# A change to a kernel

A Trainium2 kernel in raw Bass. Each change is traced through the code before it is run; then its result is given, and at the end why.

## The inputs

From the reference program:

~~~python
kernel_name = 'mk_xattn_ffn_d2_seqx_r8_28faa9'
~~~

The reference program's inputs, by name, type and shape:

~~~text
x: float32 [4, 512, 128]
ctx_1024: float32 [4, 77, 128]
mask_BxSxS2_ik0: int32 [4, 512, 77]
L0_xattn_fm_w: float32 [8, 8]
L0_xattn_fm_b: float32 [8]
L0_xattn_fc_w: float32 [128, 256]
L0_xattn_fc_b: float32 [128]
L0_ffn_gate_W: float32 [128, 8]
L0_ffn_W1: float32 [8, 128, 64]
L0_ffn_b1: float32 [8, 64]
L0_ffn_W2: float32 [8, 64, 128]
L0_ffn_b2: float32 [8, 128]
L0_ffn_Ws1: float32 [128, 64]
L0_ffn_bs1: float32 [64]
L0_ffn_Ws2: float32 [64, 128]
L0_ffn_bs2: float32 [128]
L0_ffn_route_scale: float32 []
L1_xattn_Wq: float32 [128, 128]
L1_xattn_bq: float32 [128]
L1_xattn_Wk: float32 [128, 128]
L1_xattn_bk: float32 [128]
L1_xattn_Wv: float32 [128, 128]
L1_xattn_bv: float32 [128]
L1_xattn_Wo: float32 [128, 128]
L1_xattn_bo: float32 [128]
L1_ffn_gate_w: float32 [8, 128]
L1_ffn_gate_up_w: float32 [8, 1024, 128]
L1_ffn_down_w: float32 [8, 128, 512]
~~~

## The kernel

This version passes the check below. Parts that the changes do not touch are left out, as marked.

~~~python
from contextlib import ExitStack
import concourse.bass as bass
from concourse import mybir
F32 = mybir.dt.float32
F32R = mybir.dt.float32r
BF16 = mybir.dt.bfloat16
I32 = mybir.dt.int32
ALU = mybir.AluOpType
ACT = mybir.ActivationFunctionType
AX = mybir.AxisListType
P = 128
NB, SEQ, D = 4, 512, 128
NI = SEQ // P
KEYS = 77
HEADS, HD, FD = 16, 8, 16
HH = HEADS // 2
HK = HH * KEYS
NC = -(-HK // P)
E0, H0 = 8, 64
E1, F1 = 8, 512
EPS = 1e-5
BIG = 3.0e38
SCALE = float(D) ** -0.5
def chunk_rows(c):
    return min(P, HK - c * P)
def chunk_heads(c):
    first = c * P // KEYS
    last = (c * P + chunk_rows(c) - 1) // KEYS
    return first, last + 1
def two_layer_kernel(nc, A, out):
    with ExitStack() as ctx:
        def sem(name):
            return ctx.enter_context(nc.semaphore(name))
        def sb(name, shape, dt=F32, at=ctx):
            return at.enter_context(nc.sbuf_tensor(name, shape, dt))
        ps = ctx.enter_context(nc.psum_tensor("ps", [P, 8, 512], F32))
        bank = [ps[:, i, :] for i in range(8)]
        x = sb("x", [P, NB, NI, D])
        xb = sb("xb", [P, NB, NI, D])
        xn = sb("xn", [P, NB, NI, D])
        xnT = sb("xnT", [P, NB, SEQ])
# ... lines 42 to 44 left out
        ident = sb("ident", [P, P])
        identb = sb("identb", [P, P], BF16)
        identr = sb("identr", [P, P], F32R)
        neghalf = sb("neghalf", [P, NI])
# ... lines 49 to 63 left out
        mask_i = sb("mask_i", [P, NB, NI * KEYS], I32)
# ... lines 65 to 68 left out
        iota8 = sb("iota8", [P, NI, E0])
        sel = sb("sel", [3 * HEADS, 2, NC * P], BF16)
        selG = sb("selG", [3 * E0, 4, P], BF16)
        selGt = sb("selGt", [3 * E0, 3, 4 * P], BF16)
        r_s = sb("r_s", [P, 2, NI, E0])
        r_a = sb("r_a", [P, 2, NI, E0])
        r_b = sb("r_b", [P, 2, NI, E0])
        r_o1 = sb("r_o1", [P, 2, NI, E0])
        r_o2 = sb("r_o2", [P, 2, NI, E0])
        r_m = sb("r_m", [P, 2, 6, NI])
        gate = sb("gate", [P, NB, NI, E0])
        l0 = ExitStack()
        ctx_tok = sb("ctx_tok", [KEYS, NB, D], at=l0)
        ctxT = sb("ctxT", [P, NB * KEYS], at=l0)
# ... lines 83 to 85 left out
        KT = sb("KT", [P, NB * KEYS], at=l0)
        VT = sb("VT", [P, NB * KEYS], at=l0)
# ... lines 88 to 103 left out
        nm = sb("nm", [P, 2, NI, 3, HEADS], BF16, at=l0)
        nmr = sb("nmr", [P, 2, NI, HEADS], at=l0)
        nmT = sb("nmT", [3 * HEADS, 2, SEQ], BF16, at=l0)
        early = ExitStack()
        kf = sb("kf", [P, 2, NB * KEYS], at=early)
        kfhi = sb("kfhi", [P, 2, NB * KEYS], F32R, at=early)
        kflo = sb("kflo", [P, 2, NB * KEYS], F32R, at=early)
# ... lines 111 to 115 left out
        on = sb("on", [P, NI, HEADS * FD], at=l0)
        onT = sb("onT", [P, NI, 2, P], at=l0)
        l0.close()
        hraw = sb("hraw", [P, 2, SEQ])
        hg = sb("hg", [P, 2, 4, SEQ])
        hs = sb("hs", [H0, 2, SEQ])
        g3 = sb("g3", [P, NB, NI, 3, E0], BF16)
        g3r = sb("g3r", [P, NB, NI, E0])
        gT3 = sb("gT3", [3 * E0, NB, SEQ], BF16)
        sc = sb("sc", [P, 2, NI, KEYS])
        scm = sb("scm", [P, 2, NI])
        pr = sb("pr", [P, 2, NI, KEYS])
        prT = sb("prT", [KEYS, 2, SEQ])
        srec = sb("srec", [P, 2, NI])
        upn = sb("upn", [P, E1, 8, D])
        dnn = sb("dnn", [P, E1, F1])
        upT = sb("upT", [P, E1, 2 * F1])
        dnT = sb("dnT", [P, E1, 4, D])
        gl = hraw
        hT = hg
        n_ld = [0]
        def load_sem(name):
            return sem("ld_" + name)
        ld_x = [load_sem(f"x{b}") for b in range(NB)]
        ld_ctx, ld_fm, ld_w, ld_small, ld_mask = (load_sem(n) for n in ("ctx", "fm", "w", "small", "mask"))
        ld_up = [load_sem(f"up{e}") for e in range(E1)]
        ld_dn = [load_sem(f"dn{e}") for e in range(E1)]
        stored = sem("stored")
        pool_ident, pool_const, pool_mask, pool_ind, pool_kb = (sem("pool_" + n) for n in ("ident", "const", "mask", "ind", "kb"))
# ... lines 145 to 150 left out
        dve_mv, dve_xn, pe_xT, xT_ready = sem("dve_mv"), sem("dve_xn"), sem("pe_xT"), sem("act_xT")
# ... lines 152 to 155 left out
        dve_x = sem("dve_x")
        pe_lg, act_lg, dve_g, pe_gT, dve_gT, pe_G, pe_h, act_h, dve_hg, pe_y = (
            sem(n) for n in ("pe_lg", "act_lg", "dve_g", "pe_gT", "dve_gT", "pe_G", "pe_h", "act_h", "dve_hg", "pe_y"))
        pe_s1, dve_s1, act_s1, pe_pT, act_pT, pe_o1 = (sem(n) for n in ("pe_s1", "dve_s1", "act_s1", "pe_pT", "act_pT", "pe_o1"))
        pe_upT, act_upT, dve_upT = sem("pe_upT"), sem("act_upT"), sem("dve_upT")
        pe_gu, act_gl, dve_hT, pe_dn, dve_acc = (sem(n) for n in ("pe_gu", "act_gl", "dve_hT", "pe_dn", "dve_acc"))
        x_dram = A["x"].rearrange("b (p i) d -> b p (i d)", i=NI)
        out_dram = out.rearrange("b (p i) d -> b p (i d)", i=NI)
        mask_dram = A["mask_BxSxS2_ik0"].rearrange("b (p i) k -> b p (i k)", i=NI)
        def row(name):
            return A[name].rearrange("(a n) -> a n", a=1)
        def col(name):
            return A[name].rearrange("(n a) -> n a", a=1)
        def everywhere(name, n=P):
            return A[name].partition_broadcast(n)
        block = ctx.enter_context(nc.Block())
        N_SMALL = 14
        N_FM = 2
        N_W = 9
        @block.sync
        def _(sp):
            sp.dma_start(ctx_tok[:, :, :], A["ctx_1024"].rearrange("b k d -> k b d")).then_inc(ld_ctx, 16)
            sp.dma_start(fm[:, 0:HD], A["L0_xattn_fm_w"]).then_inc(ld_fm, 16)
            sp.dma_start(fm[:, HD:HD + 1], col("L0_xattn_fm_b")).then_inc(ld_fm, 16)
            for b in range(NB):
                sp.dma_start(x[:, b, :, :].rearrange("p i d -> p (i d)"), x_dram[b]).then_inc(ld_x[b], 16)
            for n, name in enumerate(("Wq", "Wk", "Wv", "Wo")):
                sp.dma_start(wnat[:, n, :], A["L1_xattn_" + name]).then_inc(ld_w, 16)
            for n, name in enumerate(("bq", "bk", "bv")):
                sp.dma_start(bqkv[:, n:n + 1], col("L1_xattn_" + name)).then_inc(ld_w, 16)
            sp.dma_start(fcn[:, :, :], A["L0_xattn_fc_w"].rearrange("n (a f) -> n a f", a=2)).then_inc(ld_w, 16)
            sp.dma_start(gate1n[:, :], A["L1_ffn_gate_w"]).then_inc(ld_w, 16)
# ... lines 188 to 197 left out
            for t in range(3):
                sp.dma_start(b2[E0 * t:E0 * t + E0, :], A["L0_ffn_b2"]).then_inc(ld_small, 16)
            sp.dma_start(route_scale[:, :], A["L0_ffn_route_scale"].partition_broadcast(P)).then_inc(ld_small, 16)
            for b in range(NB):
                sp.dma_start(mask_i[:, b, :], mask_dram[b]).then_inc(ld_mask, 16)
            sp.wait_ge(pe_fc, NB)
            sp.wait_ge(dve_on, NB * NI)
            sp.wait_ge(act_onT, NB * NI)
            for e in range(E1):
                sp.dma_start(upn[:, e, :, :], A["L1_ffn_gate_up_w"][e].rearrange("(c f) h -> f c h", f=P)).then_inc(ld_up[e], 16)
                sp.dma_start(dnn[:, e, :], A["L1_ffn_down_w"][e]).then_inc(ld_dn[e], 16)
            for b in range(NB):
                sp.wait_ge(dve_acc, NI * ((E1 - 1) * NB + b + 1))
                sp.dma_start(out_dram[b], x[:, b, :, :].rearrange("p i d -> p (i d)")).then_inc(stored, 16)
            sp.wait_ge(stored, 16 * NB)
        def wide(ap, *shape):
            return ap.to_broadcast(list(shape))
        @block.gpsimd
        def _(g):
            link = [0]
            def ordered(ins):
                link[0] += 1
                ins.then_inc(pool_const, 1)
                g.wait_ge(pool_const, link[0])
# ... lines 222 to 226 left out
            def layernorm_rstd(k):
                for b in range(NB):
                    g.wait_ge(dve_mv, k * NB + b + 1)
                    ordered(g.tensor_scalar(rstd[:, b, :], mv[:, b, :, 1], EPS, None, ALU.add))
                    g.tensor_tensor(rstd[:, b, :], rstd[:, b, :], neghalf[:, :], ALU.pow).then_inc(pool_rstd, 1)
# ... lines 232 to 290 left out
            layernorm_rstd(2)
            add_bias(2)
            layernorm_rstd(3)
        @block.vector
        def _(v):
            link = [0]
            def step(ins):
                link[0] += 1
                ins.then_inc(dve_link, 1)
            def settle():
                v.wait_ge(dve_link, link[0])
# ... lines 302 to 311 left out
            def layernorm_apply(k, b):
                v.wait_ge(pool_rstd, k * NB + b + 1)
                for i in range(NI):
                    v.tensor_scalar(xn[:, b, i, :], x[:, b, i, :], mv[:, b, i, 0:1], rstd[:, b, i:i + 1],
                                    ALU.subtract, ALU.mult).then_inc(dve_xn, 1)
            def route(b, scores, sem_done):
                s, a, t = r_s[:, b % 2], r_a[:, b % 2], r_b[:, b % 2]
                o1, o2, m = r_o1[:, b % 2], r_o2[:, b % 2], r_m[:, b % 2]
                def w(i):
                    return wide(m[:, i, :].unsqueeze(2), P, NI, E0)
                def first_best(src, best, onehot, i):
                    step(v.tensor_reduce(m[:, i, :], src, AX.X, ALU.max))
                    settle()
                    step(v.tensor_tensor(t, src, w(i), ALU.is_equal))
                    settle()
                    step(v.tensor_tensor(t, t, iota8[:, :, :], ALU.mult))
                    settle()
                    step(v.tensor_reduce(m[:, i + 1, :], t, AX.X, ALU.max))
                    settle()
                    step(v.tensor_tensor(onehot, t, w(i + 1), ALU.is_equal))
                    settle()
                first_best(s, None, o1, 0)
                step(v.scalar_tensor_tensor(out=a, in0=o1, scalar=-BIG, in1=s, op0=ALU.mult, op1=ALU.add))
                settle()
                first_best(a, None, o2, 2)
                step(v.tensor_tensor(m[:, 4, :], m[:, 0, :], m[:, 2, :], ALU.add))
                settle()
                step(v.reciprocal(m[:, 5, :], m[:, 4, :]))
                settle()
                step(v.tensor_tensor(m[:, 0, :], m[:, 0, :], m[:, 5, :], ALU.mult))
                step(v.tensor_tensor(m[:, 2, :], m[:, 2, :], m[:, 5, :], ALU.mult))
                settle()
                step(v.tensor_tensor(o1, o1, w(0), ALU.mult))
                step(v.tensor_tensor(o2, o2, w(2), ALU.mult))
                settle()
            v.wait_ge(ld_fm, 16 * N_FM)
            v.tensor_copy(fmrep[:, :, :], wide(fm[:, 0:HD].unsqueeze(1), HD, HEADS, HD)).then_inc(dve_c, 1)
            v.wait_ge(pe_ctxT, 1)
            v.tensor_copy(ctxT[:, :], bank[0][:, 0:NB * KEYS]).then_inc(dve_ctxT, 1)
# ... lines 351 to 443 left out
            for b in range(NB):
# ... lines 445 to 450 left out
                step(v.tensor_scalar(s, s, route_scale[:, 0:1], None, ALU.mult))
                settle()
                route(b, s, None)
                o1, o2, r = r_o1[:, b % 2], r_o2[:, b % 2], g3r[:, b]
                step(v.tensor_tensor(r, o1, o2, ALU.add))
                settle()
                step(v.tensor_copy(g3[:, b, :, 0, :], r))
# ... lines 458 to 482 left out
                    layernorm_apply(2, b - 2)
            layernorm_apply(2, NB - 1)
            for b in range(NB):
                v.wait_ge(pe_s1, b + 1)
                if b >= 2:
                    v.wait_ge(act_s1, b - 1)
                s = sc[:, b % 2]
                step(v.tensor_tensor(s, bank[4 + b % 2][:, 0:NI * KEYS].rearrange("p (i k) -> p i k", i=NI),
# ... lines 491 to 515 left out
            for b in range(NB):
# ... lines 517 to 520 left out
                settle()
                v.tensor_tensor(t, lg, wide(m[:, 0, :].unsqueeze(2), P, NI, E1), ALU.subtract).then_inc(dve_g, 1)
                v.wait_ge(act_lg, NB + b + 1)
                route(b, s, None)
                step(v.tensor_tensor(gate[:, b], r_o1[:, b % 2], r_o2[:, b % 2], ALU.add))
                settle()
            for n in range(E1 * NB + 1):
                if n < E1 * NB:
                    for c in range(4):
                        j = 4 * n + c
                        v.wait_ge(act_gl, j + 1)
                        if n >= 2 and c == 0:
                            v.wait_ge(pe_dn, n - 1)
                        v.tensor_tensor(hT[:, n % 2, c, :], gl[:, j % 2, :], bank[2 + j % 2], ALU.mult).then_inc(dve_hT, 1)
                if n >= 1:
                    e, b = divmod(n - 1, NB)
                    v.wait_ge(pe_dn, n)
                    if n > NB:
                        v.wait_ge(dve_acc, (n - NB) * NI)
                    for i in range(NI):
                        v.scalar_tensor_tensor(out=x[:, b, i, :], in0=bank[4 + (n - 1) % 2][:, i * D:(i + 1) * D],
                                               scalar=gate[:, b, i, e:e + 1], in1=x[:, b, i, :],
                                               op0=ALU.mult, op1=ALU.add).then_inc(dve_acc, 1)
        @block.scalar
        def _(s):
            def copy_xT(k, b, src):
                s.wait_ge(pe_xT, k * NB + b + 1)
                s.activation(xnT[:, b, :], src, ACT.Copy).then_inc(xT_ready, 1)
# ... lines 549 to 594 left out
            for b in range(NB):
                for c in range(5):
# ... lines 597 to 603 left out
                    else:
                        if b >= 2:
                            s.wait_ge(pe_y, b - 1)
                        s.activation(hs[:, b % 2, :], bank[1 + n % 2][0:H0, :], ACT.Gelu, bias=bs1[:, 0:1]).then_inc(act_h, 1)
            for b in range(NB):
                copy_xT(2, b, bank[b])
            for b in range(NB):
                s.wait_ge(dve_s1, b + 1)
                if b >= 2:
                    s.wait_ge(pe_pT, b - 1)
                s.activation(pr[:, b % 2], sc[:, b % 2], ACT.Exp, scale=-SCALE).then_inc(act_s1, 1)
            for b in range(NB):
                s.wait_ge(pe_pT, b + 1)
                if b >= 2:
                    s.wait_ge(pe_o1, 2 * (b - 1))
# ... lines 619 to 621 left out
            for b in range(NB):
                s.wait_ge(dve_g, NB + b + 1)
                s.activation(r_s[:, b % 2], r_a[:, b % 2], ACT.Exp).then_inc(act_lg, 1)
            for e in range(E1):
                for c in range(3):
                    n = 3 * e + c
                    s.wait_ge(pe_upT, n + 1)
                    dst = upT[:, e, c * 512:(c + 1) * 512] if c < 2 else dnT[:, e, :, :].rearrange("p c d -> p (c d)")
                    s.activation(dst, bank[n % 2], ACT.Copy).then_inc(act_upT, 1)
            for n in range(E1 * NB * 4):
                s.wait_ge(pe_gu, n + 1)
                if n >= 2:
                    s.wait_ge(dve_hT, n - 1)
                s.activation(gl[:, n % 2, :], bank[n % 2], ACT.Gelu).then_inc(act_gl, 1)
        @block.tensor
        def _(pe):
            def mm(out_, lhsT, rhs, start=True, stop=True):
                return pe.matmul(out_, lhsT, rhs, start=start, stop=stop, skip_group_check=True)
            def transpose_xn(k, b, dst):
                for i in range(NI):
                    pe.wait_ge(dve_xn, (k * NB + b) * NI + i + 1)
                    ins = pe.transpose(dst[:, i * P:(i + 1) * P], xn[:, b, i, :], ident[:, :])
                ins.then_inc(pe_xT, 1)
# ... lines 645 to 795 left out
            for b in range(NB + 1):
# ... lines 797 to 819 left out
                if b >= 1:
# ... lines 821 to 833 left out
                    ins.then_inc(pe_y, 1)
            pe.wait_ge(dve_x, 2 * NB)
            for b in range(NB):
                transpose_xn(2, b, bank[b])
            for b in range(NB):
                pe.wait_ge(xT_ready, 2 * NB + b + 1)
                if b >= 2:
                    pe.wait_ge(dve_s1, b - 1)
                for i in range(NI):
                    o = bank[4 + b % 2][:, i * KEYS:(i + 1) * KEYS]
                    mm(o, xnT[:, b, i * P:(i + 1) * P], keyA[:, b * KEYS:(b + 1) * KEYS], True, False)
                    ins = mm(o, ones_row[:, :], keyc[:, b * KEYS:(b + 1) * KEYS], False, True)
                ins.then_inc(pe_s1, 1)
            for b in range(NB + 1):
                if b < NB:
                    pe.wait_ge(act_s1, b + 1)
                    if b >= 2:
                        pe.wait_ge(act_pT, b - 1)
                    for i in range(NI):
                        ins = pe.transpose(bank[b % 2][0:KEYS, i * P:(i + 1) * P], pr[:, b % 2, i, :], ident[:, :])
                    ins.then_inc(pe_pT, 1)
                if b >= 1:
                    p = b - 1
# ... lines 857 to 871 left out
                for i in range(NI):
                    ins = mm(bank[4 + b][:, i * E1:(i + 1) * E1], xnT[:, b, i * P:(i + 1) * P], gate1[:, :])
                ins.then_inc(pe_lg, 1)
            for e in range(E1):
                pe.wait_ge(ld_up[e], 16)
                pe.wait_ge(ld_dn[e], 16)
                for c in range(3):
                    n = 3 * e + c
                    if n >= 2:
                        pe.wait_ge(act_upT, n - 1)
                    for j in range(4):
                        src = upn[:, e, 4 * c + j, :] if c < 2 else dnn[:, e, j * P:(j + 1) * P]
                        ins = pe.transpose(bank[n % 2][:, j * P:(j + 1) * P], src, ident[:, :])
                    ins.then_inc(pe_upT, 1)
            pe.wait_ge(act_upT, 3 * E1)
            for n in range(E1 * NB + 1):
                if n < E1 * NB:
                    e, b = divmod(n, NB)
                    for c in range(4):
                        j = 4 * n + c
                        if j >= 2:
                            pe.wait_ge(dve_hT, j - 1)
                        mm(bank[j % 2], upT[:, e, c * P:(c + 1) * P], xnT[:, b, :])
                        mm(bank[2 + j % 2], upT[:, e, F1 + c * P:F1 + (c + 1) * P], xnT[:, b, :]).then_inc(pe_gu, 1)
                if n >= 1:
                    e, b = divmod(n - 1, NB)
                    pe.wait_ge(dve_hT, 4 * n)
                    if n >= 3:
                        pe.wait_ge(dve_acc, (n - 2) * NI)
                    elif n == 1:
                        pe.wait_ge(act_lg, 2 * NB)
                    for i in range(NI):
                        for c in range(4):
                            ins = mm(bank[4 + (n - 1) % 2][:, i * D:(i + 1) * D],
                                     hT[:, (n - 1) % 2, c, i * P:(i + 1) * P], dnT[:, e, c, :], c == 0, c == 3)
                    ins.then_inc(pe_dn, 1)
_INS = ["x", "ctx_1024", "mask_BxSxS2_ik0", "L0_xattn_fm_w", "L0_xattn_fm_b", "L0_xattn_fc_w", "L0_xattn_fc_b",
        "L0_ffn_gate_W", "L0_ffn_W1", "L0_ffn_b1", "L0_ffn_W2", "L0_ffn_b2", "L0_ffn_Ws1", "L0_ffn_bs1", "L0_ffn_Ws2",
        "L0_ffn_bs2", "L0_ffn_route_scale", "L1_xattn_Wq", "L1_xattn_bq", "L1_xattn_Wk", "L1_xattn_bk", "L1_xattn_Wv",
        "L1_xattn_bv", "L1_xattn_Wo", "L1_xattn_bo", "L1_ffn_gate_w", "L1_ffn_gate_up_w", "L1_ffn_down_w"]
def kernel(**inputs):
# ... lines 913 to 918 left out
    for name in _INS:
# ... lines 920 to 923 left out
        aps[name] = nc.dram_tensor(f"in_{name}_dram", a.shape, _mybir.dt.from_np(a.dtype), kind="ExternalInput").ap()
    out = nc.dram_tensor("out_0_dram", (NB, SEQ, D), F32, kind="ExternalOutput").ap()
# ... lines 926 to 929 left out
~~~

## The check

Each version is built for the chip and then run in the instruction-level simulator with its race detector on. The run must end, and the outputs must be finite and agree with the reference within bounds. A version can fail by a data race, a semaphore race, a deadlock, NaN or inf, wrong values, a read of memory that it has not written, or a refusal by the build. The simulator fills memory that was never written with NaN and refuses most reads of bytes that still belong to an earlier tile.

## Change 1, to the kernel above

~~~diff
--- before.py
+++ after.py
@@ -18,6 +18,11 @@
 NC = -(-HK // P)
 E0, H0 = 8, 64
 E1, F1 = 8, 512
+WR = 3
+NT = NB * NI
+CH = 2
+ROWS = NT * P
+NBLK = CH * NT + E1 - 1
 EPS = 1e-5
 BIG = 3.0e38
 SCALE = float(D) ** -0.5
@@ -76,7 +81,6 @@
         r_o1 = sb("r_o1", [P, 2, NI, E0])
         r_o2 = sb("r_o2", [P, 2, NI, E0])
         r_m = sb("r_m", [P, 2, 6, NI])
-        gate = sb("gate", [P, NB, NI, E0])
         l0 = ExitStack()
         ctx_tok = sb("ctx_tok", [KEYS, NB, D], at=l0)
         ctxT = sb("ctxT", [P, NB * KEYS], at=l0)
@@ -116,23 +120,72 @@
         on = sb("on", [P, NI, HEADS * FD], at=l0)
         onT = sb("onT", [P, NI, 2, P], at=l0)
         l0.close()
-        hraw = sb("hraw", [P, 2, SEQ])
-        hg = sb("hg", [P, 2, 4, SEQ])
-        hs = sb("hs", [H0, 2, SEQ])
-        g3 = sb("g3", [P, NB, NI, 3, E0], BF16)
-        g3r = sb("g3r", [P, NB, NI, E0])
-        gT3 = sb("gT3", [3 * E0, NB, SEQ], BF16)
         sc = sb("sc", [P, 2, NI, KEYS])
         scm = sb("scm", [P, 2, NI])
         pr = sb("pr", [P, 2, NI, KEYS])
         prT = sb("prT", [KEYS, 2, SEQ])
         srec = sb("srec", [P, 2, NI])
-        upn = sb("upn", [P, E1, 8, D])
-        dnn = sb("dnn", [P, E1, F1])
-        upT = sb("upT", [P, E1, 2 * F1])
-        dnT = sb("dnT", [P, E1, 4, D])
-        gl = hraw
-        hT = hg
+        upn = sb("upn", [P, WR, 8, D])
+        dnn = sb("dnn", [P, WR, F1])
+        uphi = sb("uphi", [P, E1 * 2 * F1], F32R)
+        uplo = sb("uplo", [P, E1 * 2 * F1], F32R)
+        dnT = sb("dnT", [P, E1 * F1])
+        onehot = sb("onehot", [P, CH, NT, E1])
+        wgt = sb("wgt", [P, CH, NT])
+        cnt = sb("cnt", [P, NT + 1, E1], BF16)
+        lower = sb("lower", [P, P], BF16)
+        onesb = sb("onesb", [P, P], BF16)
+        before = sb("before", [P, E1, E1])
+        iota_n = sb("iota_n", [P, E1, NT])
+        iota_k = sb("iota_k", [P, NBLK])
+        iota_r = sb("iota_r", [P, P], BF16)
+        tile_q = sb("tile_q", [P, CH * NT], BF16)
+        p_one = sb("p_one", [P, 1])
+        pad_row = sb("pad_row", [P, 1])
+        m_n = sb("m_n", [P, E1])
+        m_cmp = sb("m_cmp", [P, E1, NT])
+        m_nb = sb("m_nb", [P, E1])
+        m_bb = sb("m_bb", [P, E1])
+        m_ce = sb("m_ce", [P, E1])
+        m_lt = sb("m_lt", [P, E1, E1])
+        m_at = sb("m_at", [P, NT, E1])
+        m_pos = sb("m_pos", [P, CH * NT])
+        m_posi = sb("m_posi", [P, 3, CH * NT], I32)
+        m_posf = sb("m_posf", [P, 2, CH * NT])
+        m_pe = sb("m_pe", [P, CH, NT, E1])
+        m_k = sb("m_k", [1, NBLK, E1])
+        m_kf = sb("m_kf", [1, NBLK])
+        blk_e = sb("blk_e", [1, NBLK], I32)
+        inv = sb("inv", [P, 2, NBLK])
+        row_f = sb("row_f", [P, 3, NBLK])
+        src_row = sb("src_row", [P, NBLK], I32)
+        dst_row = sb("dst_row", [P, NBLK], I32)
+        gidx = sb("gidx", [P, 2], I32)
+        sidx = sb("sidx", [P, 2], I32)
+        carrier = sb("carrier", [P, 1])
+        mlp = ExitStack()
+        hraw = sb("hraw", [P, 2, SEQ], at=mlp)
+        hg = sb("hg", [P, 2, 4, SEQ], at=mlp)
+        hs = sb("hs", [H0, 2, SEQ], at=mlp)
+        g3 = sb("g3", [P, NB, NI, 3, E0], BF16, at=mlp)
+        g3r = sb("g3r", [P, NB, NI, E0], at=mlp)
+        gT3 = sb("gT3", [3 * E0, NB, SEQ], BF16, at=mlp)
+        mlp.close()
+        slots = ExitStack()
+        r_hot = sb("r_hot", [P, CH * NT, P], BF16, at=slots)
+        b_hot = sb("b_hot", [P, CH * NT, NBLK], BF16, at=slots)
+        b_val = sb("b_val", [P, CH * NT, 2, NBLK], BF16, at=slots)
+        slots.close()
+        yc = sb("yc", [P, 2, CH, NI, D])
+        gl = sb("gl", [P, 2, F1])
+        hh = sb("hh", [P, 2, F1])
+        hhT = sb("hhT", [P, 2, 4, P])
+        xg = sb("xg", [P, 2, D])
+        xghi = sb("xghi", [P, 2, P], F32R)
+        xglo = sb("xglo", [P, 2, P], F32R)
+        yb = sb("yb", [P, 2, D])
+        xn_dram = nc.dram_tensor("xn_dram", (ROWS, D), F32, kind="Internal").ap()
+        y_dram = nc.dram_tensor("y_dram", (CH * ROWS + P, D), F32, kind="Internal").ap()
         n_ld = [0]
         def load_sem(name):
             return sem("ld_" + name)
@@ -158,10 +211,18 @@
             sem(n) for n in ("pe_lg", "act_lg", "dve_g", "pe_gT", "dve_gT", "pe_G", "pe_h", "act_h", "dve_hg", "pe_y"))
         pe_s1, dve_s1, act_s1, pe_pT, act_pT, pe_o1 = (sem(n) for n in ("pe_s1", "dve_s1", "act_s1", "pe_pT", "act_pT", "pe_o1"))
         pe_upT, act_upT, dve_upT = sem("pe_upT"), sem("act_upT"), sem("dve_upT")
-        pe_gu, act_gl, dve_hT, pe_dn, dve_acc = (sem(n) for n in ("pe_gu", "act_gl", "dve_hT", "pe_dn", "dve_acc"))
-        x_dram = A["x"].rearrange("b (p i) d -> b p (i d)", i=NI)
-        out_dram = out.rearrange("b (p i) d -> b p (i d)", i=NI)
-        mask_dram = A["mask_BxSxS2_ik0"].rearrange("b (p i) k -> b p (i k)", i=NI)
+        dve_cnt, pe_rank, dve_hot, pe_inv, dve_idx = (sem(n) for n in ("dve_cnt", "pe_rank", "dve_hot", "pe_inv", "dve_idx"))
+        pe_xg, dve_xg, pe_up, act_gl, dve_h, pe_hT, act_hT, pe_y1, dve_y1 = (
+            sem(n) for n in ("pe_xg", "dve_xg", "pe_up", "act_gl", "dve_h", "pe_hT", "act_hT", "pe_y1", "dve_y1"))
+        xn_stored = sem("xn_stored")
+        gathered = [sem("gathered0"), sem("gathered1")]
+        scattered = [sem("scattered0"), sem("scattered1")]
+        y_loaded = [sem(f"y_loaded{b}") for b in range(NB)]
+        dve_out = sem("dve_out")
+        pool_gidx, pool_sidx = sem("pool_gidx"), sem("pool_sidx")
+        x_dram = A["x"].rearrange("b (i p) d -> b p i d", p=P)
+        out_dram = out.rearrange("b (i p) d -> b p i d", p=P)
+        mask_dram = A["mask_BxSxS2_ik0"].rearrange("b (i p) k -> b p i k", p=P)
         def row(name):
             return A[name].rearrange("(a n) -> a n", a=1)
         def col(name):
@@ -178,7 +239,7 @@
             sp.dma_start(fm[:, 0:HD], A["L0_xattn_fm_w"]).then_inc(ld_fm, 16)
             sp.dma_start(fm[:, HD:HD + 1], col("L0_xattn_fm_b")).then_inc(ld_fm, 16)
             for b in range(NB):
-                sp.dma_start(x[:, b, :, :].rearrange("p i d -> p (i d)"), x_dram[b]).then_inc(ld_x[b], 16)
+                sp.dma_start(x[:, b, :, :], x_dram[b]).then_inc(ld_x[b], 16)
             for n, name in enumerate(("Wq", "Wk", "Wv", "Wo")):
                 sp.dma_start(wnat[:, n, :], A["L1_xattn_" + name]).then_inc(ld_w, 16)
             for n, name in enumerate(("bq", "bk", "bv")):
@@ -199,16 +260,30 @@
                 sp.dma_start(b2[E0 * t:E0 * t + E0, :], A["L0_ffn_b2"]).then_inc(ld_small, 16)
             sp.dma_start(route_scale[:, :], A["L0_ffn_route_scale"].partition_broadcast(P)).then_inc(ld_small, 16)
             for b in range(NB):
-                sp.dma_start(mask_i[:, b, :], mask_dram[b]).then_inc(ld_mask, 16)
+                sp.dma_start(mask_i[:, b, :].rearrange("p (i k) -> p i k", i=NI), mask_dram[b]).then_inc(ld_mask, 16)
             sp.wait_ge(pe_fc, NB)
             sp.wait_ge(dve_on, NB * NI)
             sp.wait_ge(act_onT, NB * NI)
             for e in range(E1):
-                sp.dma_start(upn[:, e, :, :], A["L1_ffn_gate_up_w"][e].rearrange("(c f) h -> f c h", f=P)).then_inc(ld_up[e], 16)
-                sp.dma_start(dnn[:, e, :], A["L1_ffn_down_w"][e]).then_inc(ld_dn[e], 16)
-            for b in range(NB):
-                sp.wait_ge(dve_acc, NI * ((E1 - 1) * NB + b + 1))
-                sp.dma_start(out_dram[b], x[:, b, :, :].rearrange("p i d -> p (i d)")).then_inc(stored, 16)
+                if e >= WR:
+                    sp.wait_ge(pe_upT, 3 * (e - WR + 1))
+                sp.dma_start(upn[:, e % WR, :, :], A["L1_ffn_gate_up_w"][e].rearrange("(c f) h -> f c h", f=P)).then_inc(ld_up[e], 16)
+                sp.dma_start(dnn[:, e % WR, :], A["L1_ffn_down_w"][e]).then_inc(ld_dn[e], 16)
+            for b in range(NB):
+                sp.wait_ge(dve_xn, (3 * NB + b + 1) * NI)
+                sp.dma_start(xn_dram[b * SEQ:(b + 1) * SEQ, :].rearrange("(i p) d -> p i d", p=P), xn[:, b, :, :]).then_inc(xn_stored, 16)
+            for s in range(2):
+                sp.wait_ge(scattered[s], 16 * ((NBLK - s + 1) // 2))
+            for b in range(NB):
+                if b >= 2:
+                    sp.wait_ge(dve_out, b - 1)
+                for c in range(CH):
+                    sp.dma_start(yc[:, b % 2, c, :, :],
+                                 y_dram[c * ROWS + b * SEQ:c * ROWS + (b + 1) * SEQ, :].rearrange("(i p) d -> p i d", p=P))\
+                        .then_inc(y_loaded[b], 16)
+            for b in range(NB):
+                sp.wait_ge(dve_out, b + 1)
+                sp.dma_start(out_dram[b], x[:, b, :, :]).then_inc(stored, 16)
             sp.wait_ge(stored, 16 * NB)
         def wide(ap, *shape):
             return ap.to_broadcast(list(shape))
@@ -291,6 +366,55 @@
             layernorm_rstd(2)
             add_bias(2)
             layernorm_rstd(3)
+            def const(t, value=None, **iota):
+                if value is not None:
+                    ordered(g.memset(t, value))
+                else:
+                    ordered(g.iota(t, allow_small_or_imprecise_dtypes=True, **iota))
+            const(lower[:, :], 1.0)
+            ordered(g.affine_select(out=lower[:, :], in_=lower[:, :], compare_op=ALU.is_gt, fill=0.0, base=0,
+                                    pattern=[[1, P]], channel_multiplier=-1))
+            const(onesb[:, :], 1.0)
+            const(cnt[:, NT, :], 0.0)
+            const(before[:, :, :], 1.0)
+            ordered(g.affine_select(out=before[:, :, :], in_=before[:, :, :], compare_op=ALU.is_gt, fill=0.0, base=0,
+                                    pattern=[[1, E1], [-1, E1]], channel_multiplier=0))
+            const(iota_n[:, :, :], pattern=[[0, E1], [P, NT]], base=0, channel_multiplier=0)
+            const(iota_k[:, :], pattern=[[1, NBLK]], base=0, channel_multiplier=0)
+            const(iota_r[:, :], pattern=[[1, P]], base=0, channel_multiplier=0)
+            const(tile_q[:, :], pattern=[[1, CH * NT]], base=0, channel_multiplier=0)
+            const(p_one[:, :], pattern=[[0, 1]], base=1, channel_multiplier=1)
+            const(pad_row[:, :], pattern=[[0, 1]], base=CH * ROWS + 1, channel_multiplier=1)
+            g.memset(gidx[:, :], 0).then_inc(pool_mask, 1)
+            def gather(k, s):
+                g.tensor_copy(gidx[:, s:s + 1], src_row[:, bass.ds(k, 1)]).then_inc(pool_gidx, 1)
+                g.wait_ge(pool_gidx, k + 1)
+                g.tensor_copy(carrier[:, :], neghalf[:, 0:1])
+                g.indirect_dma_start(xg[:, s, :], None, xn_dram, bass.IndirectOffsetOnAxis(ap=gidx[:, s:s + 1], axis=0))\
+                    .then_inc(gathered[s], 16)
+            def scatter(k, s):
+                g.wait_ge(dve_y1, k + 1)
+                g.tensor_copy(sidx[:, s:s + 1], dst_row[:, bass.ds(k, 1)]).then_inc(pool_sidx, 1)
+                g.wait_ge(pool_sidx, k + 1)
+                g.tensor_copy(carrier[:, :], neghalf[:, 0:1])
+                g.indirect_dma_start(y_dram, bass.IndirectOffsetOnAxis(ap=sidx[:, s:s + 1], axis=0), yb[:, s, :], None)\
+                    .then_inc(scattered[s], 16)
+            g.wait_ge(dve_idx, 1)
+            g.wait_ge(xn_stored, 16 * NB)
+            for k in range(2):
+                gather(k, k)
+            for k in range(2):
+                g.wait_ge(pe_xg, k + 1)
+                gather(k + 2, k)
+            with g.Fori(2, NBLK - 3, 2) as k0:
+                for s in range(2):
+                    g.wait_ge(pe_xg, k0 + s + 1)
+                    gather(k0 + s + 2, s)
+                    scatter(k0 + s - 2, s)
+            g.wait_ge(pe_xg, NBLK - 2)
+            gather(NBLK - 1, (NBLK - 1) % 2)
+            for k in range(NBLK - 5, NBLK):
+                scatter(k, k % 2)
         @block.vector
         def _(v):
             link = [0]
@@ -340,9 +464,6 @@
                 settle()
                 step(v.tensor_tensor(m[:, 0, :], m[:, 0, :], m[:, 5, :], ALU.mult))
                 step(v.tensor_tensor(m[:, 2, :], m[:, 2, :], m[:, 5, :], ALU.mult))
-                settle()
-                step(v.tensor_tensor(o1, o1, w(0), ALU.mult))
-                step(v.tensor_tensor(o2, o2, w(2), ALU.mult))
                 settle()
             v.wait_ge(ld_fm, 16 * N_FM)
             v.tensor_copy(fmrep[:, :, :], wide(fm[:, 0:HD].unsqueeze(1), HD, HEADS, HD)).then_inc(dve_c, 1)
@@ -451,7 +572,10 @@
                 step(v.tensor_scalar(s, s, route_scale[:, 0:1], None, ALU.mult))
                 settle()
                 route(b, s, None)
-                o1, o2, r = r_o1[:, b % 2], r_o2[:, b % 2], g3r[:, b]
+                o1, o2, r, m = r_o1[:, b % 2], r_o2[:, b % 2], g3r[:, b], r_m[:, b % 2]
+                step(v.tensor_tensor(o1, o1, wide(m[:, 0, :].unsqueeze(2), P, NI, E0), ALU.mult))
+                step(v.tensor_tensor(o2, o2, wide(m[:, 2, :].unsqueeze(2), P, NI, E0), ALU.mult))
+                settle()
                 step(v.tensor_tensor(r, o1, o2, ALU.add))
                 settle()
                 step(v.tensor_copy(g3[:, b, :, 0, :], r))
@@ -483,6 +607,12 @@
                     layernorm_apply(2, b - 2)
             layernorm_apply(2, NB - 1)
             for b in range(NB):
+                for e in (2 * b, 2 * b + 1):
+                    for c in range(2):
+                        n = 2 * e + c
+                        cols = slice(n * SEQ, (n + 1) * SEQ)
+                        v.wait_ge(act_upT, 3 * e + c + 1)
+                        v.tensor_tensor(uplo[:, cols], bank[2 + c], uphi[:, cols].bitcast(F32), ALU.subtract).then_inc(dve_upT, 1)
                 v.wait_ge(pe_s1, b + 1)
                 if b >= 2:
                     v.wait_ge(act_s1, b - 1)
@@ -522,25 +652,109 @@
                 v.tensor_tensor(t, lg, wide(m[:, 0, :].unsqueeze(2), P, NI, E1), ALU.subtract).then_inc(dve_g, 1)
                 v.wait_ge(act_lg, NB + b + 1)
                 route(b, s, None)
-                step(v.tensor_tensor(gate[:, b], r_o1[:, b % 2], r_o2[:, b % 2], ALU.add))
-                settle()
-            for n in range(E1 * NB + 1):
-                if n < E1 * NB:
-                    for c in range(4):
-                        j = 4 * n + c
-                        v.wait_ge(act_gl, j + 1)
-                        if n >= 2 and c == 0:
-                            v.wait_ge(pe_dn, n - 1)
-                        v.tensor_tensor(hT[:, n % 2, c, :], gl[:, j % 2, :], bank[2 + j % 2], ALU.mult).then_inc(dve_hT, 1)
-                if n >= 1:
-                    e, b = divmod(n - 1, NB)
-                    v.wait_ge(pe_dn, n)
-                    if n > NB:
-                        v.wait_ge(dve_acc, (n - NB) * NI)
+                o1, o2, tiles = r_o1[:, b % 2], r_o2[:, b % 2], slice(b * NI, (b + 1) * NI)
+                step(v.tensor_copy(onehot[:, 0, tiles, :], o1))
+                step(v.tensor_copy(onehot[:, 1, tiles, :], o2))
+                step(v.tensor_copy(wgt[:, 0, tiles], m[:, 0, :]))
+                step(v.tensor_copy(wgt[:, 1, tiles], m[:, 2, :]))
+                v.tensor_tensor(cnt[:, tiles, :], o1, o2, ALU.add).then_inc(dve_cnt, 1)
+            rank = bank[6][:, 0:(NT + 1) * E1].rearrange("p (t e) -> p t e", e=E1)
+            v.wait_ge(pool_mask, 4)
+            v.wait_ge(pe_rank, 1)
+            step(v.tensor_copy(m_n[:, :], rank[:, NT, :]))
+            settle()
+            step(v.tensor_tensor(m_cmp[:, :, :], wide(m_n[:, :].unsqueeze(2), P, E1, NT), iota_n[:, :, :], ALU.is_gt))
+            settle()
+            step(v.tensor_reduce(m_nb[:, :], m_cmp[:, :, :], AX.X, ALU.add))
+            settle()
+            step(v.tensor_tensor(m_lt[:, :, :], wide(m_nb[:, :].unsqueeze(1), P, E1, E1), before[:, :, :], ALU.mult))
+            settle()
+            step(v.tensor_reduce(m_bb[:, :], m_lt[:, :, :], AX.X, ALU.add))
+            settle()
+            step(v.tensor_tensor(m_ce[:, :], m_bb[:, :], m_nb[:, :], ALU.add))
+            step(v.scalar_tensor_tensor(out=m_at[:, :, :], in0=wide(m_bb[:, :].unsqueeze(1), P, NT, E1), scalar=float(P),
+                                        in1=rank[:, 0:NT, :], op0=ALU.mult, op1=ALU.add))
+            settle()
+            step(v.tensor_tensor(m_pe[:, :, :, :], onehot[:, :, :, :], wide(m_at[:, :, :].unsqueeze(1), P, CH, NT, E1), ALU.mult))
+            settle()
+            step(v.tensor_reduce(m_pos[:, :].rearrange("p (c t) -> p c t", c=CH), m_pe[:, :, :, :], AX.X, ALU.add))
+            settle()
+            step(v.tensor_copy(m_posi[:, 0, :], m_pos[:, :]))
+            settle()
+            step(v.tensor_scalar(m_posi[:, 1, :], m_posi[:, 0, :], P - 1, None, ALU.bitwise_and))
+            step(v.tensor_scalar(m_posi[:, 2, :], m_posi[:, 0, :], 7, None, ALU.logical_shift_right))
+            settle()
+            step(v.tensor_copy(m_posf[:, :, :], m_posi[:, 1:3, :]))
+            settle()
+            step(v.tensor_tensor(b_hot[:, :, :], wide(m_posf[:, 1, :].unsqueeze(2), P, CH * NT, NBLK),
+                                 wide(iota_k[:, :].unsqueeze(1), P, CH * NT, NBLK), ALU.is_equal))
+            for n in range(CH * NT):
+                step(v.tensor_scalar(r_hot[:, n, :], iota_r[:, :], m_posf[:, 0, n:n + 1], None, ALU.is_equal))
+            settle()
+            step(v.tensor_tensor(b_val[:, :, 0, :], b_hot[:, :, :], wide(tile_q[:, :].unsqueeze(2), P, CH * NT, NBLK), ALU.mult))
+            step(v.tensor_scalar(b_val[:, :, 1, :], b_hot[:, :, :], p_one[:, 0:1], None, ALU.mult))
+            settle()
+            step(v.tensor_tensor(m_k[:, :, :], wide(m_ce[0:1, :].unsqueeze(1), 1, NBLK, E1),
+                                 wide(iota_k[0:1, :].unsqueeze(2), 1, NBLK, E1), ALU.is_le))
+            settle()
+            step(v.tensor_reduce(m_kf[:, :], m_k[:, :, :], AX.X, ALU.add))
+            settle()
+            v.tensor_scalar(blk_e[:, :], m_kf[:, :], float(E1 - 1), None, ALU.min).then_inc(dve_hot, 1)
+            v.wait_ge(pe_inv, 1)
+            step(v.tensor_copy(inv[:, :, :], bank[7][:, 0:2 * NBLK].rearrange("p (a k) -> p a k", a=2)))
+            settle()
+            q, u, row, t0, t1 = inv[:, 0, :], inv[:, 1, :], row_f[:, 0, :], row_f[:, 1, :], row_f[:, 2, :]
+            step(v.scalar_tensor_tensor(out=row, in0=q, scalar=float(P), in1=u, op0=ALU.mult, op1=ALU.add))
+            step(v.tensor_scalar(t0, q, float(NT), -float(ROWS), ALU.is_ge, ALU.mult))
+            step(v.tensor_scalar(t1, u, 0.0, pad_row[:, 0:1], ALU.is_equal, ALU.mult))
+            settle()
+            step(v.scalar_tensor_tensor(out=t0, in0=row, scalar=-1.0, in1=t0, op0=ALU.add, op1=ALU.add))
+            step(v.scalar_tensor_tensor(out=t1, in0=row, scalar=-1.0, in1=t1, op0=ALU.add, op1=ALU.add))
+            settle()
+            step(v.tensor_scalar(src_row[:, :], t0, 0.0, None, ALU.max))
+            settle()
+            v.tensor_copy(dst_row[:, :], t1).then_inc(dve_idx, 1)
+            def split_xg(k, s):
+                v.wait_ge(pe_xg, k + 1)
+                v.tensor_copy(xghi[:, s, :], bank[7][:, 0:P]).then_inc(dve_xg, 1)
+                v.wait_ge(dve_xg, 2 * k + 1)
+                v.tensor_tensor(xglo[:, s, :], bank[7][:, 0:P], xghi[:, s, :].bitcast(F32), ALU.subtract).then_inc(dve_xg, 1)
+            def gate_up(k, s, first=False):
+                v.wait_ge(act_gl, k + 1)
+                if not first:
+                    v.wait_ge(pe_hT, k - 1)
+                v.tensor_tensor(hh[:, s, :], gl[:, s, :], bank[2 + s], ALU.mult).then_inc(dve_h, 1)
+            def copy_y(k, s, first=False):
+                v.wait_ge(pe_y1, k + 1)
+                if not first:
+                    v.wait_ge(scattered[s], 8 * k - 8 * s)
+                v.tensor_copy(yb[:, s, :], bank[6][:, 0:D]).then_inc(dve_y1, 1)
+            split_xg(0, 0)
+            for k in range(4):
+                gate_up(k, k % 2, first=k < 2)
+                if k >= 2:
+                    copy_y(k - 2, k % 2, first=True)
+                split_xg(k + 1, (k + 1) % 2)
+            with v.Fori(4, NBLK - 1, 2) as k0:
+                for s in range(2):
+                    gate_up(k0 + s, s)
+                    copy_y(k0 + s - 2, s)
+                    split_xg(k0 + s + 1, 1 - s)
+            gate_up(NBLK - 1, 0)
+            for k in range(NBLK - 3, NBLK):
+                copy_y(k, k % 2)
+            for b in range(NB):
+                v.wait_ge(y_loaded[b], 32)
+                for c in range(CH):
                     for i in range(NI):
-                        v.scalar_tensor_tensor(out=x[:, b, i, :], in0=bank[4 + (n - 1) % 2][:, i * D:(i + 1) * D],
-                                               scalar=gate[:, b, i, e:e + 1], in1=x[:, b, i, :],
-                                               op0=ALU.mult, op1=ALU.add).then_inc(dve_acc, 1)
+                        at = yc[:, b % 2, c, i, :]
+                        ins = v.scalar_tensor_tensor(out=x[:, b, i, :], in0=at, scalar=wgt[:, c, b * NI + i:b * NI + i + 1],
+                                                     in1=x[:, b, i, :], op0=ALU.mult, op1=ALU.add)
+                        if c < CH - 1 or i < NI - 1:
+                            step(ins)
+                    if c < CH - 1:
+                        settle()
+                ins.then_inc(dve_out, 1)
         @block.scalar
         def _(s):
             def copy_xT(k, b, src):
@@ -607,7 +821,15 @@
                         s.activation(hs[:, b % 2, :], bank[1 + n % 2][0:H0, :], ACT.Gelu, bias=bs1[:, 0:1]).then_inc(act_h, 1)
             for b in range(NB):
                 copy_xT(2, b, bank[b])
-            for b in range(NB):
+            def copy_weights(e):
+                for c in range(3):
+                    s.wait_ge(pe_upT, 3 * e + c + 1)
+                    cols = slice((2 * e + c) * SEQ, (2 * e + c + 1) * SEQ)
+                    dst = uphi[:, cols] if c < 2 else dnT[:, e * F1:(e + 1) * F1]
+                    s.activation(dst, bank[2 + c] if c < 2 else bank[0], ACT.Copy).then_inc(act_upT, 1)
+            for b in range(NB):
+                copy_weights(2 * b)
+                copy_weights(2 * b + 1)
                 s.wait_ge(dve_s1, b + 1)
                 if b >= 2:
                     s.wait_ge(pe_pT, b - 1)
@@ -622,17 +844,27 @@
             for b in range(NB):
                 s.wait_ge(dve_g, NB + b + 1)
                 s.activation(r_s[:, b % 2], r_a[:, b % 2], ACT.Exp).then_inc(act_lg, 1)
-            for e in range(E1):
-                for c in range(3):
-                    n = 3 * e + c
-                    s.wait_ge(pe_upT, n + 1)
-                    dst = upT[:, e, c * 512:(c + 1) * 512] if c < 2 else dnT[:, e, :, :].rearrange("p c d -> p (c d)")
-                    s.activation(dst, bank[n % 2], ACT.Copy).then_inc(act_upT, 1)
-            for n in range(E1 * NB * 4):
-                s.wait_ge(pe_gu, n + 1)
-                if n >= 2:
-                    s.wait_ge(dve_hT, n - 1)
-                s.activation(gl[:, n % 2, :], bank[n % 2], ACT.Gelu).then_inc(act_gl, 1)
+            def gelu(k, s_, first=False):
+                s.wait_ge(pe_up, k + 1)
+                if not first:
+                    s.wait_ge(dve_h, k - 1)
+                s.activation(gl[:, s_, :], bank[s_], ACT.Gelu).then_inc(act_gl, 1)
+            def copy_hT(k, s_, first=False):
+                s.wait_ge(pe_hT, k + 1)
+                if not first:
+                    s.wait_ge(pe_y1, k - 1)
+                s.activation(hhT[:, s_, :, :].rearrange("p c t -> p (c t)"), bank[4], ACT.Copy).then_inc(act_hT, 1)
+            for k in range(4):
+                gelu(k, k % 2, first=k < 2)
+                if k >= 1:
+                    copy_hT(k - 1, (k - 1) % 2, first=k <= 2)
+            with s.Fori(4, NBLK - 1, 2) as k0:
+                for s_ in range(2):
+                    gelu(k0 + s_, s_)
+                    copy_hT(k0 + s_ - 1, 1 - s_)
+            gelu(NBLK - 1, 0)
+            copy_hT(NBLK - 2, 1)
+            copy_hT(NBLK - 1, 0)
         @block.tensor
         def _(pe):
             def mm(out_, lhsT, rhs, start=True, stop=True):
@@ -835,7 +1067,25 @@
             pe.wait_ge(dve_x, 2 * NB)
             for b in range(NB):
                 transpose_xn(2, b, bank[b])
-            for b in range(NB):
+            def turn_weights(e):
+                pe.wait_ge(ld_up[e], 16)
+                pe.wait_ge(ld_dn[e], 16)
+                for c in range(3):
+                    if c == 2:
+                        pe.wait_ge(xT_ready, 2 * NB + NB)
+                        if e >= 1:
+                            pe.wait_ge(act_upT, 3 * e)
+                    elif e >= 1:
+                        pe.wait_ge(dve_upT, 2 * (e - 1) + c + 1)
+                    else:
+                        pe.wait_ge(xT_ready, 2 * NB + NB)
+                    for j in range(4):
+                        src = upn[:, e % WR, 4 * c + j, :] if c < 2 else dnn[:, e % WR, j * P:(j + 1) * P]
+                        ins = pe.transpose((bank[2 + c] if c < 2 else bank[0])[:, j * P:(j + 1) * P], src, ident[:, :])
+                    ins.then_inc(pe_upT, 1)
+            for b in range(NB):
+                turn_weights(2 * b)
+                turn_weights(2 * b + 1)
                 pe.wait_ge(xT_ready, 2 * NB + b + 1)
                 if b >= 2:
                     pe.wait_ge(dve_s1, b - 1)
@@ -844,6 +1094,7 @@
                     mm(o, xnT[:, b, i * P:(i + 1) * P], keyA[:, b * KEYS:(b + 1) * KEYS], True, False)
                     ins = mm(o, ones_row[:, :], keyc[:, b * KEYS:(b + 1) * KEYS], False, True)
                 ins.then_inc(pe_s1, 1)
+            pe.wait_ge(act_upT, 3 * E1)
             for b in range(NB + 1):
                 if b < NB:
                     pe.wait_ge(act_s1, b + 1)
@@ -872,39 +1123,74 @@
                 for i in range(NI):
                     ins = mm(bank[4 + b][:, i * E1:(i + 1) * E1], xnT[:, b, i * P:(i + 1) * P], gate1[:, :])
                 ins.then_inc(pe_lg, 1)
-            for e in range(E1):
-                pe.wait_ge(ld_up[e], 16)
-                pe.wait_ge(ld_dn[e], 16)
-                for c in range(3):
-                    n = 3 * e + c
-                    if n >= 2:
-                        pe.wait_ge(act_upT, n - 1)
-                    for j in range(4):
-                        src = upn[:, e, 4 * c + j, :] if c < 2 else dnn[:, e, j * P:(j + 1) * P]
-                        ins = pe.transpose(bank[n % 2][:, j * P:(j + 1) * P], src, ident[:, :])
-                    ins.then_inc(pe_upT, 1)
-            pe.wait_ge(act_upT, 3 * E1)
-            for n in range(E1 * NB + 1):
-                if n < E1 * NB:
-                    e, b = divmod(n, NB)
-                    for c in range(4):
-                        j = 4 * n + c
-                        if j >= 2:
-                            pe.wait_ge(dve_hT, j - 1)
-                        mm(bank[j % 2], upT[:, e, c * P:(c + 1) * P], xnT[:, b, :])
-                        mm(bank[2 + j % 2], upT[:, e, F1 + c * P:F1 + (c + 1) * P], xnT[:, b, :]).then_inc(pe_gu, 1)
-                if n >= 1:
-                    e, b = divmod(n - 1, NB)
-                    pe.wait_ge(dve_hT, 4 * n)
-                    if n >= 3:
-                        pe.wait_ge(dve_acc, (n - 2) * NI)
-                    elif n == 1:
-                        pe.wait_ge(act_lg, 2 * NB)
-                    for i in range(NI):
-                        for c in range(4):
-                            ins = mm(bank[4 + (n - 1) % 2][:, i * D:(i + 1) * D],
-                                     hT[:, (n - 1) % 2, c, i * P:(i + 1) * P], dnT[:, e, c, :], c == 0, c == 3)
-                    ins.then_inc(pe_dn, 1)
+            pe.wait_ge(dve_x, 3 * NB)
+            pe.wait_ge(pool_mask, 4)
+            pe.wait_ge(dve_cnt, NB)
+            rank = bank[6][:, 0:(NT + 1) * E1]
+            mm(rank, lower[:, :], cnt[:, :, :].rearrange("p t e -> p (t e)"), True, False)
+            for t in range(NT):
+                left = NT - t
+                ins = mm(rank[:, (t + 1) * E1:].rearrange("p (t e) -> p t e", e=E1), onesb[:, :],
+                         wide(cnt[:, t:t + 1, :], P, left, E1), False, t == NT - 1)
+            ins.then_inc(pe_rank, 1)
+            pe.wait_ge(dve_hot, 1)
+            pe.wait_ge(act_lg, 2 * NB)
+            for n in range(CH * NT):
+                ins = mm(bank[7][:, 0:2 * NBLK], r_hot[:, n, :], b_val[:, n, :, :].rearrange("p a k -> p (a k)"),
+                         n == 0, n == CH * NT - 1)
+            ins.then_inc(pe_inv, 1)
+            def turn_xg(k, s, first=False):
+                pe.wait_ge(gathered[s], 8 * k - 8 * s + 16)
+                if not first:
+                    pe.wait_ge(dve_xg, 2 * k)
+                pe.transpose(bank[7][:, 0:P], xg[:, s, :], ident[:, :]).then_inc(pe_xg, 1)
+            def up(k, s, first=False):
+                e = pe.value_load(blk_e[0:1, bass.ds(k, 1)], min_val=0, max_val=E1 - 1)
+                pe.wait_ge(dve_xg, 2 * k + 2)
+                if not first:
+                    pe.wait_ge(dve_h, k - 1)
+                for a in range(2):
+                    o = bank[2 * a + s]
+                    mm(o, xghi[:, s, :], uphi[:, bass.ds(e * (2 * F1) + a * F1, F1)], True, False)
+                    mm(o, xghi[:, s, :], uplo[:, bass.ds(e * (2 * F1) + a * F1, F1)], False, False)
+                    ins = mm(o, xglo[:, s, :], uphi[:, bass.ds(e * (2 * F1) + a * F1, F1)], False, True)
+                ins.then_inc(pe_up, 1)
+            def turn_h(k, s, first=False):
+                pe.wait_ge(dve_h, k + 1)
+                if not first:
+                    pe.wait_ge(act_hT, k)
+                for c in range(4):
+                    ins = pe.transpose(bank[4][:, c * P:(c + 1) * P], hh[:, s, c * P:(c + 1) * P], ident[:, :])
+                ins.then_inc(pe_hT, 1)
+            def down(k, s, first=False):
+                e = pe.value_load(blk_e[0:1, bass.ds(k, 1)], min_val=0, max_val=E1 - 1)
+                pe.wait_ge(act_hT, k + 1)
+                if not first:
+                    pe.wait_ge(dve_y1, k)
+                for c in range(4):
+                    ins = mm(bank[6][:, 0:D], hhT[:, s, c, :], dnT[:, bass.ds(e * F1 + c * P, P)], c == 0, c == 3)
+                ins.then_inc(pe_y1, 1)
+            pe.wait_ge(dve_upT, 2 * E1)
+            turn_xg(0, 0, first=True)
+            for k in range(4):
+                up(k, k % 2, first=k < 2)
+                if k >= 2:
+                    down(k - 2, k % 2, first=k == 2)
+                if k >= 1:
+                    turn_h(k - 1, (k - 1) % 2, first=k == 1)
+                turn_xg(k + 1, (k + 1) % 2)
+            with pe.Fori(4, NBLK - 1, 2) as k0:
+                for s in range(2):
+                    up(k0 + s, s)
+                    down(k0 + s - 2, s)
+                    turn_h(k0 + s - 1, 1 - s)
+                    turn_xg(k0 + s + 1, 1 - s)
+            up(NBLK - 1, 0)
+            down(NBLK - 3, 0)
+            turn_h(NBLK - 2, 1)
+            down(NBLK - 2, 1)
+            turn_h(NBLK - 1, 0)
+            down(NBLK - 1, 0)
 _INS = ["x", "ctx_1024", "mask_BxSxS2_ik0", "L0_xattn_fm_w", "L0_xattn_fm_b", "L0_xattn_fc_w", "L0_xattn_fc_b",
         "L0_ffn_gate_W", "L0_ffn_W1", "L0_ffn_b1", "L0_ffn_W2", "L0_ffn_b2", "L0_ffn_Ws1", "L0_ffn_bs1", "L0_ffn_Ws2",
         "L0_ffn_bs2", "L0_ffn_route_scale", "L1_xattn_Wq", "L1_xattn_bq", "L1_xattn_Wk", "L1_xattn_bk", "L1_xattn_Wv",
~~~

### Trace

1. Diff in order.
 - Constants: WR=3, NT=16, CH=2, ROWS=2048, NBLK=39.
 - SBUF: `gate` goes. Rings `upn`/`dnn` have 3 slots. `uphi`/`uplo` (F32R), routing buffers and index columns are added, and `dnT` is reshaped. `mlp`, `slots` and the last group share space. DRAM gets `xn_dram` and `y_dram`.
 - Semaphores are added for rank, inverse, gather, scatter and block stages. x/out/mask tokens become `(i p)`.
 - SP: ring waits, `xn` store, `yc` loads, stores.
 - Pool: constants, gather/scatter loop.
 - DVE: weight multiply moved out of `route`, `uplo`, slot arithmetic, block pipeline, combine.
 - ACT: weight copies moved earlier, gelu and hT loops.
 - PE: weight turns inside the score loop, rank and inverse matmuls, block loop.

2. Token layout. `x_dram`, `out_dram` and `mask_dram` all use `(i p)`. The `xn_dram` row is b*512+i*128+p, and the `yc` load uses the same split. The four agree.

3. `route` now ends after the two normalising multiplies and a `settle()`. Layer 0 multiplies o1 and o2 by m[0] and m[2], then settles before `r`. Layer 1 keeps the one-hots and copies m[0], m[2] to `wgt`. The b+2 route overwrites slot b%2 later, behind the `settle()` calls of the b+1 route.

4. Weight ring. For e=3 SP waits `pe_upT` >= 3, which is expert 0 turned; e=7 waits 15, expert 4 turned. PE reaches expert 2 only after `dve_upT` 3, and DVE splits experts 0 and 1 before it waits `pe_s1` 1. PE posts that after turning 0 and 1, so there is no cycle. ACT copies 0 and 1, then waits `dve_s1` 1. The last trip has the same shape.

5. Banks 2 and 3 during weight turns. Chunk c of expert e waits `dve_upT` >= 2(e-1)+c+1; that subtract itself followed `act_upT` 3(e-1)+c+1, so both readers are done. Bank 0 waits `act_upT` 3e. Could a later PE write overwrite bank 2 while DVE still splits expert 7? PE waits only `act_upT` 24 there. However, ACT's pT copies follow its `act_s1` for b=3, which needs `dve_s1` 4, issued after the last splits on DVE. The o1 waits themselves are among unprinted lines; a consumer of `prT` must follow those copies.

6. Rank. `lower[p,m]` keeps m-p>0, so as lhsT it counts earlier partitions. The first matmul starts all 136 columns; the 16 others add with start False over columns (t+1)*8 onward. Column NT holds totals, `cnt[:,NT]` being zero. All writes stay in bank 6. That bank held the logits of b=2, and DVE passed them before `dve_cnt` 4.

7. Slots. `m_nb` = ceil(n/128); `before[e,j]` is j<e; position = 128*start+rank. The maximum block count is 32+7=39. `bitwise_and` 127 and shift 7 act on int32. The bf16 values are at most 128 and exact. Inverse: q=c*16+t, u=p+1. dst=128q+u-1, which equals c*2048+token. src subtracts 2048 when q>=16. An empty slot gives src max(-1,0)=0 and dst -1+4097+p=4096+p, below 4224. Every real y row gets one write.

8. `m_pe` uses a multiply with free shape 2x16x8 and a broadcast `m_at`; 16x8 is contiguous, so it is at most three free dimensions. The reduction keeps three. The local `row` in the vector function shadows the helper, which no printed line calls.

9. Are the pool constants ready? Each is followed by its `pool_const` wait, then `g.memset(gidx...).then_inc(pool_mask, 1)`, and PE and DVE wait 4. Whether three increments precede lies in unprinted lines, so that count stays unproved.

10. Aliasing. `slots` is overwritten by `yc`, `gl` and `hh`. Gathers wait `dve_idx`, which follows `pe_inv`, the last read of `r_hot` and `b_val`. The writes of these three follow the gathers. The old `mlp` readers precede layer-1 work through `dve_x`. Layer-0 overlap with `upn` rests on `pe_fc`, `dve_on`, `act_onT`. Some `l0` names are unprinted. The space total cannot be formed from what is printed.

11. Block loops. PE prologue covers up 0-3, down 0-1, turn_h 0-2, turn_xg 0-4. Fori(4,38,2) runs k0=4..36: up to 37, down to 35, turn_h to 36, turn_xg to 38. The tail finishes 38. DVE: gate 0-3 then 4-37 then 38; copy_y 0-1, 2-35, 36-38; split 0-4, 5-38. ACT: gelu to 38; hT 0-2, 3-36, 37, 38. Pool: gathers 0-3, 4-37, 38; scatters 0-33, 34-38. Each count is 39.

12. Thresholds.
 - k=5: `gathered[1]` >= 48, the third odd gather. `scattered[1]` >= 32 before yb[1] is rewritten, two odd scatters. One DMA is outstanding per semaphore.
 - k=20: `gathered[0]` >= 176, the eleventh.
 - SP ends at 320 and 304, for 20 and 19 scatters.

13. Is a slot reused too soon? Bank s and 2+s wait `dve_h` k-1, which is after gelu k-2 as well. `gl` has the same wait. `hh` waits `pe_hT` k-1, `hhT` waits `pe_y1` k-1, bank 4 `act_hT` k, bank 6 `dve_y1` k, bank 7 `dve_xg` 2k. `xghi` for k+1 is written after gate_up(k), which implies up(k) and so up(k-1). `gidx` reuse waits `pe_xg`, and `sidx` reuse passes through copy_y's `scattered` wait.

14. Deadlock trial at k=4. PE up(4) needs gather 4, which Pool issues after `pe_xg` 3. Scatter(0) needs `dve_y1` 1, already given by copy_y(0). copy_y(2) then waits `scattered[0]` 16 and gets it. The last gather, 38, waits `pe_xg` 37, given in PE's last loop pass.

15. Do scatters collide in DRAM? Scatters k and k+1 can both be in flight, and both may hold padding at partition p, writing row 4096+p. The Trainium skill's DMA page says same-queue DMAs are not ordered, so this overlap is real. Those rows are never read: the `yc` loads stop at row 4096. Values are safe. Whether the detector resolves indirect rows is not shown by these lines.

16. Operand rules. Matmul pairs are F32R with F32R, F32 with F32 or BF16 with BF16. The indirect DMAs sit on Pool with int32 offsets and no repeated row within one DMA. Combine waits `y_loaded[b]` 32, settles between c=0 and c=1 on the same `x`, and its last instruction signals SP after FIFO predecessors.

17. Weighing. Dataflow, counts and slot reuse close. The riskiest access is the pair of overlapping scatters to the padding rows, harmless in value but unordered; `scattered[s]` closes only same-slot pairs. Behind it stand the unprinted `pool_mask` count and the space total. No certain failure follows from the printed lines, so a pass is expected, with a data race as the main alternative.

Verdict before the run: it passes the check (chance of passing: 69 in 100).

### Result

The version deadlocked.

~~~text
DeadlockException: Deadlock detected!
simulate(): machine quiescent with 44 timeline(s) still parked — deadlock:
  core 0 I-111: parked on SemWait { wait: SyncWait { sync_type: semaphore, id: 155, ant_name: Some("dve_xn"), wait_mode: sem_ge_imm, wait_value: Some(52), wait_reg: None }, receive_overhead_ns: 0 }
  core 0 I-1248: parked on SemWait { wait: SyncWait { sync_type: semaphore, id: 191, ant_name: Some("act_upT"), wait_mode: sem_ge_imm, wait_value: Some(19), wait_reg: None }, receive_overhead_ns: 7 }
  core 0 I-2047: parked on SemWait { wait: SyncWait { sync_type: semaphore, id: 187, ant_name: Some("pe_pT"), wait_mode: sem_ge_imm, wait_value: Some(1), wait_reg: None }, receive_overhead_ns: 8 }
[cut]
~~~

## Trying a fix

The message, cut after three waits, parks a `dve_xn` wait at 52 (SP's first `xn` store), an `act_upT` wait at 19 and a `pe_pT` wait at 1. Only DVE waits 19, for expert 6's split at b=3. ACT at b=2 has copied experts 0 to 5, which gives 18, and waits `pe_pT` 1 before reusing `pr[:, 0]`. PE posts that only after the whole score loop and `act_upT` 24, and turning expert 7 needs `dve_upT` 13, DVE's expert-6 split. The cycle closes. The `copy_weights` calls put inside ACT's exp loop set it off. A repair must let ACT copy experts 6 and 7 before its first `pe_pT` wait, yet after exp 0, whose `act_s1` 1 DVE needs at b=2. Moving only these copies keeps PE's bank-0 guard.

~~~diff
--- before.py
+++ after.py
@@ -829,6 +829,10 @@
                     s.activation(dst, bank[2 + c] if c < 2 else bank[0], ACT.Copy).then_inc(act_upT, 1)
             for b in range(NB):
-                copy_weights(2 * b)
-                copy_weights(2 * b + 1)
+                if b < NB - 1:
+                    copy_weights(2 * b)
+                    copy_weights(2 * b + 1)
+                if b == NB - 2:
+                    copy_weights(E1 - 2)
+                    copy_weights(E1 - 1)
                 s.wait_ge(dve_s1, b + 1)
                 if b >= 2:
~~~

Exps 0 and 1 precede the moved copies, so DVE finishes b=2 and splits 6 and 7, PE posts the last scores, passes `act_upT` 24 and posts `pe_pT` 1. ACT then takes exps 2 and 3. Copy order and all 24 increments stay. The pT copies still follow exp 3. No space changes. The remaining risk is later code that this deadlock hid: scatters in flight together on padding rows, the unprinted `pool_mask` count, and the dynamic loops. Chance of passing: 66 in 100.

The patched version failed with a data race.

~~~text
RaceCondition: Single-core race (core 0)
WRITE(y_dram) without proper synchronization with prior op WRITE(y_dram) that updates scattered0 to 240, but this WRITE only waited on scattered0 >= 224. Both are SDMA packets (numbered per (queue, engine) ring, over the whole run, in the order their producers registered them): prior is packet #61 on SWDGE queue 0 (qPoolDynamic) engine 12; current is packet #63 on SWDGE queue 0 (qPoolDynamic) engine 12: same ring (engine 12), but no packet from #61 up to (not including) #63 carries DMB or WB, and a bit on the later packet itself orders nothing before it. Remedy: DMB or WB on the earlier packet [cut]
[cut]
~~~

### A second try, on top of the first

The first fault is gone: the run now reaches the block loop and shows the race that the deadlock hid, the one step 15 weighed. Two writes of `y_dram` are unordered. `scattered0` reaches 240 with its fifteenth scatter, k=28. The later write saw only 224, which is what `copy_y(28)` waits for, so it is likely scatter 29 on `scattered1`. Both blocks can hold empty slots at one partition p, whose destination from `pad_row` is row 4096+p in every block. `copy_y` waits only `scattered[s]`, its own slot, and one ring does not order two writes. A repair can order neighbouring scatters or part their padding rows. A Pool wait for the other slot's 8k+8s needs no SBUF and covers every pair; the message's tail is cut.

~~~diff
--- before.py
+++ after.py
@@ -397,4 +397,5 @@
                 g.tensor_copy(sidx[:, s:s + 1], dst_row[:, bass.ds(k, 1)]).then_inc(pool_sidx, 1)
                 g.wait_ge(pool_sidx, k + 1)
+                g.wait_ge(scattered[1 - s], 8 * k + 8 * s)
                 g.tensor_copy(carrier[:, :], neghalf[:, 0:1])
                 g.indirect_dma_start(y_dram, bass.IndirectOffsetOnAxis(ap=sidx[:, s:s + 1], axis=0), yb[:, s, :], None)\
~~~

Before scatter 29 Pool waits `scattered[0]` 240, so scatter 28 has landed; before scatter 30 it waits `scattered[1]` 240. For k=0 the threshold is 0. Each wait covers a DMA that Pool has already issued, so no cycle arises, and the next increment on that semaphore is issued after the wait. Space is unchanged. The risks left are one more register threshold in Pool's loop and a fault in the final combine or in the values. Chance of passing: 86 in 100.

The patched version passed the check.

The patched version passed, so both faults are gone together; it was not run on a chip. The added wait cures the unordered writes and gives up the overlap of neighbouring scatters, even where neither block has padding. Parting the padding rows would keep it, untried. The first try says "A repair must let ACT copy experts 6 and 7 before its first `pe_pT` wait"; with NB slots in `pr`, that wait could go instead, which needs space that the printed lines do not settle.

## Why change 1 failed

A stage that waits for all of some work can be met only if no part of that work stands behind an event which the stage itself posts. Before the change, ACT copied weights after all its exps, and PE's score loop needed neither a weight copy nor `pe_pT`, so the reuse wait on `pr` was always met by the transposes that followed. After it, PE stops inside the score loop, at `dve_upT` 13 for expert 7, so taking out the later `act_upT` 24 wait alone would not end the cycle: program order already puts `pe_pT` behind the turns. A chip would hang too (not run): the Trainium skill's page on debugging hangs names unsatisfiable semaphore waits as a cause.

The second fault has its own rule. Within one ring, where as here no packet from the earlier write's up to (not including) the later write's carries DMB or WB, a later write is not ordered after an earlier write, and nothing is ordered across engines, so the rings do not order two DMAs that write the same bytes; a completion wait between them does. Before the change nothing was scattered: experts added into `x` on DVE, each add after the first expert's guarded by `dve_acc`. The message prints no row, so that the two writes meet on a padding row is inferred from the code. On a chip either order leaves only padding rows in doubt, and no load reads them.

The trace in hindsight. Step 4 went wrong. It tested the opening of the loop, where no `pe_pT` wait is issued, and closed with "The last trip has the same shape." From b=2 on, ACT also meets `if b >= 2: s.wait_ge(pe_pT, b - 1)`, which the diff prints as unchanged lines right after the `dve_s1` wait. Asking who posts `pe_pT`, and what PE waits for before that post, would have shown it. Step 5 held the `act_upT` 24 wait in hand and weighed it only as protection for bank 2, never asking whether ACT could reach 24. Step 17 repeated the error in saying that no certain failure follows from the printed lines.

Step 14 tried deadlock only in the block loops. It also misplaced one event: `pe_xg` 37 comes from `turn_xg(36)`, in the pass k0=34, not in the last pass, k0=36. Its conclusion there is unaffected. Step 16 said that no row repeats within one indirect DMA. That holds for the scatters, but a gather reads row 0 for every empty slot, as step 7 found; a repeated source row is harmless.

Step 15 found the overlapping scatters and left open whether the detector would object. The run of the first try shows that it does, once the deadlock no longer hides them, and the patched version orders them. Step 17 named this race as the main alternative, and rightly so, but it was the second fault and not the first.

To carry over. When work is moved into an earlier loop and a later stage is gated on all of it, by a wait or by program order, trace the first trip on which each old slot-reuse wait becomes active, and check that its producer does not stand behind that gate while part of that work still comes after the wait. Treat two unordered writes to the same bytes as a failure of the check even when nothing reads them.
